# A change to a kernel

A Trainium2 kernel in raw Bass. Each change is traced through the code before it is run; then its result is given, and at the end why.

## The inputs

The reference program's inputs, by name, type and shape:

~~~text
r_x: float32 [1024, 2048]
ids: int32 [1024, 4]
tbl_0: float32 [1000, 4]
tbl_1: float32 [1000000, 4]
tbl_2: float32 [1000, 4]
tbl_3: float32 [1000000, 4]
W_top1: float32 [2560, 512]
b_top1: float32 [512]
W_top2: float32 [512, 256]
b_top2: float32 [256]
W_top3: float32 [256, 1]
L0_rec_er_W1: float32 [2048, 2048]
L0_rec_er_b1: float32 [2048]
L0_rec_er_g1: float32 [2048]
L0_rec_er_be1: float32 [2048]
L0_rec_er_W2: float32 [2048, 2048]
L0_rec_er_b2: float32 [2048]
L0_rec_ei_W1: float32 [2048, 2048]
L0_rec_ei_b1: float32 [2048]
L0_rec_ei_g1: float32 [2048]
L0_rec_ei_be1: float32 [2048]
L0_rec_ei_W2: float32 [2048, 2048]
L0_rec_ei_b2: float32 [2048]
L0_rec_Wq_r: float32 [512, 512]
L0_rec_bq_r: float32 [512]
L0_rec_Wq_i: float32 [512, 512]
L0_rec_bq_i: float32 [512]
L0_rec_Wk_r: float32 [512, 512]
L0_rec_bk_r: float32 [512]
L0_rec_Wk_i: float32 [512, 512]
L0_rec_bk_i: float32 [512]
L0_rec_Wv_r: float32 [512, 512]
L0_rec_bv_r: float32 [512]
L0_rec_Wv_i: float32 [512, 512]
L0_rec_bv_i: float32 [512]
L0_rec_Wo_r: float32 [512, 512]
L0_rec_bo_r: float32 [512]
L0_rec_Wo_i: float32 [512, 512]
L0_rec_bo_i: float32 [512]
L0_rec_int_Wr: float32 [4, 512, 512]
L0_rec_int_Wi: float32 [4, 512, 512]
L0_rec_meas_Mr: float32 [512, 512]
L0_rec_meas_Mi: float32 [512, 512]
L0_rec_post_W: float32 [512, 512]
L0_rec_post_b: float32 [512]
L0_rec_post_g: float32 [512]
L0_rec_post_be: float32 [512]
~~~

## The kernel

This version passes the check below. Parts that the changes do not touch are left out, as marked.

~~~python
from contextlib import ExitStack
import concourse.bass as bass
from concourse import mybir
F32 = mybir.dt.float32
F32R = mybir.dt.float32r
BF16 = mybir.dt.bfloat16
I32 = mybir.dt.int32
U32 = mybir.dt.uint32
ACT = mybir.ActivationFunctionType
ALU = mybir.AluOpType
AX_X = mybir.AxisListType.X
P = 128
B = 1024
IN = 2048
D = 512
NT = 4
H = 8
HD = D // H
BANK = 512
KT = IN // P
DK = D // P
GROUP = 4
CB = 128
CHUNKS = B // CB
TOK = CB * NT
# ... lines 26 to 30 left out
    def sb(self, name, shape, dt=F32):
        return self.ctx.enter_context(self.nc.sbuf_tensor(self.prefix + name, shape, dt))
    def psum(self, name, shape):
        return self.ctx.enter_context(self.nc.psum_tensor(self.prefix + name, shape, F32))
    def sem(self, name):
        return self.ctx.enter_context(self.nc.semaphore(self.prefix + name))
def encoders(nc, io, scratch, keep):
# ... lines 38 to 42 left out
    with ExitStack() as ctx:
# ... lines 44 to 75 left out
        stored = m.sem("stored")
# ... lines 77 to 86 left out
        pre = scratch["pre"]
# ... lines 88 to 106 left out
        def _(pool):
# ... lines 108 to 125 left out
            def store(g):
                for b in range(8):
                    pool.wait_ge(bank_free, 8 * g + 8 + b + 1)
                    pool.dma_start(pre[g, b // 2, :, (b % 2) * HALF:(b % 2 + 1) * HALF],
                                   out_stage[:, b, :]).then_inc(stored, 16)
# ... lines 131 to 136 left out
            pool.wait_ge(stored, 16 * 8 * W1_GROUPS)
# ... lines 138 to 144 left out
            pool.wait_ge(stored, 16 * 8 * GROUPS)
            pool.wait_ge(gathered, 16 * NT * CHUNKS)
        @block.scalar
        def _(act):
            act.sem_inc(bank_free, 8)
            act.wait_ge(consts_in, 48)
            def split_w(g, k):
                act.wait_ge(w_in[k % RING], 16 * (4 * g + k // RING + 1))
                act.activation(w_hi[:, k % RING, :], w_stage[:, k % RING, :],
                               ACT.Identity).then_inc(w_hi_done, 1)
# ... lines 155 to 157 left out
            def split_src(s, k):
                act.activation(src_hi[:, k, :], src_stage[:, k % SLOTS, :], ACT.Identity).then_inc(src_hi_done, 1)
            def evacuate(g, with_stats):
                act.activation(group_bias[:, :], bias[:, bass.ds(g * GROUP, GROUP)], ACT.Copy).then_inc(bias_set, 1)
                act.wait_ge(bias_set, g + 1)
                for b in range(8):
                    act.wait_ge(bank_ready, 8 * g + b + 1)
                    if with_stats:
                        if not isinstance(g, int) or b >= 2:
                            act.wait_ge(summed, 16 * g + 2 * b - 3)
                        act.activation(square[:, b % 2, :], acc[:, b, :], ACT.Square,
                                       bias=group_bias[:, b // 2:b // 2 + 1]).then_inc(squared, 1)
                    if not isinstance(g, int) or g > 0:
                        act.wait_ge(stored, 128 * g)
                    act.activation(out_stage[:, b, :], acc[:, b, :], ACT.Identity,
                                   bias=group_bias[:, b // 2:b // 2 + 1]).then_inc(bank_free, 1)
            def make_h(e, k):
                act.wait_ge(norm_done, KT * e + k + 1)
                act.activation(src_stage[:, k % SLOTS, :], src_stage[:, k % SLOTS, :], ACT.Gelu,
                               scale=ln_g[:, e * KT + k:e * KT + k + 1],
# ... lines 178 to 194 left out
            evacuate(0, True)
            with act.Fori(1, W1_GROUPS) as g:
# ... lines 197 to 200 left out
                evacuate(g, True)
# ... lines 202 to 205 left out
            for e in range(2):
# ... lines 207 to 215 left out
                evacuate(g, False)
                make_h(e, KT - 2)
                make_h(e, KT - 1)
                with act.Fori(g + 1, g + 4) as g:
# ... lines 220 to 223 left out
                    evacuate(g, False)
            for k in range(EARLY, KT):
                split_w_later(GROUPS - 1, k)
            evacuate(GROUPS - 1, False)
        @block.vector
        def _(dve):
            def split_w(g, k):
                dve.wait_ge(w_hi_done, 16 * g + k + 1)
                dve.tensor_tensor(w_lo[:, k % RING, :], w_stage[:, k % RING, :],
                                  w_hi[:, k % RING, :].bitcast(F32), ALU.subtract).then_inc(w_ready, 1)
            def split_src(s, k):
                dve.wait_ge(src_hi_done, KT * s + k + 1)
                dve.tensor_tensor(src_lo[:, k, :], src_stage[:, k % SLOTS, :], src_hi[:, k, :].bitcast(F32),
                                  ALU.subtract).then_inc(src_ready, 1)
            def add_stats(g, e):
                for b in range(8):
                    half = slice((b % 2) * HALF, (b % 2 + 1) * HALF)
                    dve.wait_ge(squared, 8 * g + b + 1)
                    if not isinstance(g, int) or b >= 2:
# ... lines 243 to 246 left out
                    if not isinstance(g, int) or b >= 2:
# ... lines 248 to 250 left out
            def normalise(e, k):
                dve.wait_ge(src_in[k % SLOTS], 16 * (KT // SLOTS * (e + 1) + k // SLOTS + 1))
                dve.tensor_tensor(src_stage[:, k % SLOTS, :], src_stage[:, k % SLOTS, :], stats[:, e, 0, :],
                                  ALU.subtract).then_inc(centred, 1)
# ... lines 255 to 272 left out
            for e in range(2):
# ... lines 274 to 280 left out
                dve.tensor_tensor(stats[:, e, 1, :], both(1), src_stage[:, e, :],
                                  ALU.subtract).then_inc(stats_dve, 1)
# ... lines 283 to 314 left out
        def _(pe):
            def gemm(g, source):
                for k in range(KT):
                    if not isinstance(g, int):
# ... lines 319 to 356 left out
def attention(nc, io, scratch, keep):
# ... lines 358 to 362 left out
    with ExitStack() as ctx:
        m = Mem(nc, ctx, "att_")
        stage = m.sb("stage", [P, 4, D])
# ... lines 366 to 371 left out
        val = m.sb("val", [P, BLK, H, 2, HD])
# ... lines 373 to 379 left out
        out_st = m.sb("out_st", [P, 2, H, P])
# ... lines 381 to 385 left out
        tile_in = [m.sem(f"tile_in{i}") for i in range(4)]
        hi_done = m.sem("hi_done")
# ... lines 388 to 400 left out
        mixed = m.sem("mixed")
        mixed_out = m.sem("mixed_out")
        stored = [m.sem(f"stored{i}") for i in range(2)]
# ... lines 404 to 407 left out
        s_src = scratch["pre"]
        out = scratch["mixed"]
        def w_place(t):
            return t + DK if t < DK else t + 2 * DK
        def s_place(c, t):
            if isinstance(c, int) and c == 0:
                return t if t < DK else t + DK
            return None
        def first(c):
            return isinstance(c, int) and c == 0
# ... lines 418 to 422 left out
        def _(sp):
            sp.sem_inc(stored[0], 16)
            sp.sem_inc(stored[1], 16)
            sp.dma_start(qk_bias[:, :, :], io["b_qk"]).then_inc(w_bias_in, 16)
            sp.dma_start(v_bias[:, :], io["b_v"]).then_inc(w_bias_in, 16)
            def load_w(t):
                sp.wait_ge(split_done, w_place(t) - 3)
                sp.dma_start(stage[:, t % 4, :], io["w_qkv"][t]).then_inc(tile_in[t % 4], 16)
            def load(c, tiles):
                for t in tiles:
# ... lines 433 to 437 left out
                    src = s_src[9 + 4 * e:13 + 4 * e, kt, :, bass.ds(c * CB, CB)].rearrange("n p b -> p n b")
                    sp.dma_start(stage[:, t % 4, :].rearrange("p (n b) -> p n b", n=NT),
                                 src).then_inc(tile_in[t % 4], 16)
            def store(c, blk):
                sp.wait_ge(mixed_out, BLK * c + blk + 1)
                sp.dma_start(out[c, blk], out_st[:, blk % 2, :, :]).then_inc(stored[blk % 2], 16)
# ... lines 444 to 457 left out
            for i in range(2):
                sp.wait_ge(stored[i], 16 * (1 + CHUNKS * BLK // 2))
# ... lines 460 to 463 left out
        def _(act):
            act.sem_inc(bank_free[QI], 1)
            act.sem_inc(bank_free[KI], 1)
            act.wait_ge(w_bias_in, 32)
            act.activation(neg_bias[:, :], qk_bias[:, KI, :], ACT.Identity, scale=-1.0).then_inc(neg_set, 1)
            def split_w(t):
                act.wait_ge(tile_in[t % 4], 16 * (w_place(t) // 4 + 1))
                act.activation(w_hi[:, t // DK, t % DK, :], stage[:, t % 4, :], ACT.Identity).then_inc(hi_done, 1)
            def split_s(c, t):
                if s_place(c, t) is None:
                    act.wait_ge(tile_in[t % 4], 16 * (W_TILES // 4 + 2 * c + t // 4 + 1))
                else:
                    act.wait_ge(tile_in[t % 4], 16 * (s_place(c, t) // 4 + 1))
                act.activation(tokens(s_hi[:, t // DK, t % DK, :]), in_tokens(stage[:, t % 4, :]),
                               ACT.Identity).then_inc(hi_done, 1)
            def evacuate(c, mt):
                act.wait_ge(gemm_ready, 24 * c + 4 * mt + QI + 1)
                if not first(c) or mt >= 2:
                    act.wait_ge(scores_done, 4 * c + mt - 1)
                slot = mt % 2
                for h in range(2):
                    rows = slice(h * HD, (h + 1) * HD)
                    last = act.activation(q[HD:P, slot, h, :], ps[rows, QI, :], ACT.Identity,
                                          bias=qk_bias[rows, QI, mt:mt + 1])
                last.then_inc(bank_free[QI], 1)
                act.wait_ge(gemm_ready, 24 * c + 4 * mt + KI + 1)
                for h in range(2):
                    rows = slice(h * HD, (h + 1) * HD)
                    act.activation(kk[HD:P, slot, h, 0, :], ps[rows, KI, :], ACT.Identity,
                                   bias=qk_bias[rows, KI, mt:mt + 1])
                for h in range(2):
                    rows = slice(h * HD, (h + 1) * HD)
                    last = act.activation(kk[0:HD, slot, h, 1, :], ps[rows, KI, :], ACT.Identity, scale=-1.0,
                                          bias=neg_bias[rows, mt:mt + 1])
                last.then_inc(bank_free[KI], 1)
# ... lines 499 to 508 left out
            def chunk(c, last_chunk):
                evacuate(c, 0)
# ... lines 511 to 513 left out
                for mt in range(1, 4):
                    evacuate(c, mt)
# ... lines 516 to 523 left out
                act.activation(prob[:, :, :, :], prob[:, :, :, :], ACT.Exp, scale=HD ** -0.5).then_inc(exp_done, 1)
# ... lines 525 to 547 left out
        def _(dve):
            dve.sem_inc(bank_free[QR], 1)
            dve.sem_inc(bank_free[KR], 1)
# ... lines 551 to 553 left out
            def split_w(t):
                dve.wait_ge(hi_done, w_place(t) + 1)
                dve.tensor_tensor(w_lo[:, t // DK, t % DK, :], stage[:, t % 4, :],
                                  w_hi[:, t // DK, t % DK, :].bitcast(F32), ALU.subtract).then_inc(split_done, 1)
            def split_s(c, t):
                if s_place(c, t) is None:
                    dve.wait_ge(hi_done, W_TILES + 8 * c + t + 1)
                else:
                    dve.wait_ge(hi_done, s_place(c, t) + 1)
                dve.tensor_tensor(tokens(s_lo[:, t // DK, t % DK, :]), in_tokens(stage[:, t % 4, :]),
                                  tokens(s_hi[:, t // DK, t % DK, :].bitcast(F32)), ALU.subtract).then_inc(split_done, 1)
            def evacuate(c, mt):
                dve.wait_ge(gemm_ready, 24 * c + 4 * mt + QR + 1)
                if not first(c) or mt >= 2:
                    dve.wait_ge(scores_done, 4 * c + mt - 1)
                slot = mt % 2
                for h in range(2):
                    rows = slice(h * HD, (h + 1) * HD)
                    last = dve.tensor_scalar(q[0:HD, slot, h, :], ps[rows, QR, :], qk_bias[rows, QR, mt:mt + 1],
                                             None, ALU.add)
                last.then_inc(bank_free[QR], 1)
                dve.wait_ge(gemm_ready, 24 * c + 4 * mt + KR + 1)
                for h in range(2):
                    rows = slice(h * HD, (h + 1) * HD)
                    dve.tensor_scalar(kk[0:HD, slot, h, 0, :], ps[rows, KR, :], qk_bias[rows, KR, mt:mt + 1],
                                      None, ALU.add)
                for h in range(2):
                    rows = slice(h * HD, (h + 1) * HD)
                    last = dve.tensor_scalar(kk[HD:P, slot, h, 1, :], ps[rows, KR, :], qk_bias[rows, KR, mt:mt + 1],
                                             None, ALU.add)
                last.then_inc(bank_free[KR], 1)
# ... lines 585 to 595 left out
            def out_blk(c, blk):
                dve.wait_ge(mixed, BLK * c + blk + 1)
                dve.wait_ge(stored[blk % 2], 16 * (2 * c + blk // 2 + 1))
                pair = 4 + 2 * (blk % 2)
                dve.tensor_tensor(out_st[:, blk % 2, :, :],
                                  ps[:, pair:pair + 2, :].rearrange("p a (h n) -> p (a h) n", n=P),
                                  v_bias[:, :].unsqueeze(2).broadcast_to([P, H, P]), ALU.add).then_inc(mixed_out, 1)
            def chunk(c, last_chunk):
# ... lines 604 to 606 left out
                evacuate(c, 0)
# ... lines 608 to 610 left out
                for mt in range(1, 4):
                    evacuate(c, mt)
# ... lines 613 to 619 left out
                dve.tensor_tensor(flat, flat, wide_peak, ALU.subtract).then_inc(shifted, 1)
# ... lines 621 to 632 left out
                if not first(c):
                    dve.wait_ge(mixed, BLK * c)
# ... lines 635 to 658 left out
        def _(pe):
# ... lines 660 to 704 left out
            def mix(c, blk):
# ... lines 706 to 716 left out
                last.then_inc(mixed, 1)
# ... lines 718 to 725 left out
                for blk in range(BLK):
                    mix(c, blk)
            chunk(0)
            with pe.Fori(1, CHUNKS) as c:
                chunk(c)
def out_proj(nc, io, scratch, keep, int_w):
    AHEAD = 6
    QB = 32 // NT
    with ExitStack() as ctx:
        m = Mem(nc, ctx, "out_")
        stage = m.sb("stage", [P, 2, DK, TOK])
        w_hi = m.sb("w_hi", [P, 2, DK, D], F32R)
        w_lo = m.sb("w_lo", [P, 2, DK, D], F32R)
# ... lines 739 to 744 stand in the diff
        bias_in = m.sem("bias_in")
        tile_in = [m.sem(f"tile_in{i}") for i in range(2)]
        w_in = [m.sem(f"w_in{i}") for i in range(2)]
        hi_done = m.sem("hi_done")
        split_done = m.sem("split_done")
        ready = m.sem("ready")
        free = m.sem("free")
        stored = [m.sem(f"stored{i}") for i in range(2)]
        int_in = [m.sem(f"int_in{i}") for i in range(2)]
# ... lines 754 to 760 stand in the diff
        @block.sync
        def _(sp):
            sp.dma_start(bias[:, :, :], io["b_o"]).then_inc(bias_in, 16)
            def load(c):
                for r in range(2):
                    if isinstance(c, int) and c == 0:
                        sp.dma_start(w_stage(r), io["w_o"][r]).then_inc(w_in[r], 16)
                    else:
                        sp.wait_ge(split_done, 2 * c + r + 1)
                    for odd in range(2):
                        for blk in range(NT):
# ... lines 772 to 783 stand in the diff
                    sp.wait_ge(int_split, 2 * c + i + 1)
                    sp.dma_start(int_stage[:, i, :, :], io["w_int"][2 * c + i]).then_inc(int_in[i], 16)
                load(c + 1)
                store(c)
            for c in range(AHEAD, CHUNKS - 1):
                load(c + 1)
# ... lines 790 to 805 stand in the diff
                                   ps[:, 4 * r + mt, :].rearrange("p (g n b) -> p n g b", n=NT, b=QB),
                                   ACT.Identity, bias=bias[:, r, mt:mt + 1]).then_inc(free, 1)
            for r in range(2):
                act.wait_ge(w_in[r], 16)
# ... lines 810 to 820 stand in the diff
                dve.wait_ge(hi_done, place(c, r))
                dve.tensor_tensor(x_lo[:, r, :, :], stage[:, r, :, :], x_hi[:, r, :, :].bitcast(F32),
                                  ALU.subtract).then_inc(split_done, 1)
            def split_int(c, i):
                tile = (slice(None), bass.ds(2 * c + i, 1), slice(None), slice(None))
                staged = int_stage[:, i:i + 1, :, :]
                dve.wait_ge(int_in[i], 16 * c + 16)
                dve.tensor_scalar(int_w["hi"][tile], staged, 1.0, None, ALU.mult).then_inc(int_hi, 1)
                dve.wait_ge(int_hi, 2 * c + i + 1)
                dve.tensor_tensor(int_w["lo"][tile], staged, int_w["hi"][tile].bitcast(F32),
                                  ALU.subtract).then_inc(int_split, 1)
            dve.sem_inc(int_split, 2)
            for r in range(2):
                dve.wait_ge(hi_done, place(0, r) - 1)
                dve.tensor_tensor(w_lo[:, r, :, :], w_stage(r), w_hi[:, r, :, :].bitcast(F32),
                                  ALU.subtract).then_inc(split_done, 1)
# ... lines 837 to 849 stand in the diff
                for r in range(2):
                    pe.wait_ge(split_done, place(c, r))
                    for mt in range(DK):
                        pe.wait_ge(free, 8 * c + 4 * r + mt + 1)
                        for kt in range(DK):
                            hi = w_hi[:, r, kt, mt * P:(mt + 1) * P]
                            lo = w_lo[:, r, kt, mt * P:(mt + 1) * P]
                            pe.matmul(ps[:, 4 * r + mt, :], hi, x_hi[:, r, kt, :], start=kt == 0, stop=False)
                            pe.matmul(ps[:, 4 * r + mt, :], hi, x_lo[:, r, kt, :], start=False, stop=False)
                            last = pe.matmul(ps[:, 4 * r + mt, :], lo, x_hi[:, r, kt, :], start=False,
                                             stop=kt == DK - 1)
                        last.then_inc(ready, 1)
            chunk(0)
            with pe.Fori(1, CHUNKS) as c:
                chunk(c)
def interference(nc, io, scratch, keep, int_w):
    RE, IM, NEG = range(3)
# ... lines 867 to 869 left out
    TILES = NT * CHUNKS
    TINY = 1e-36
    ZERO_SQ = 1.0201e-36
    with ExitStack() as ctx:
        m = Mem(nc, ctx, "int_")
        stage = m.sb("stage", [P, 2, 2, D])
        a_hi = m.sb("a_hi", [P, 2, 3, D], F32R)
        a_lo = m.sb("a_lo", [P, 2, 3, D], F32R)
# ... lines 878 to 884 left out
        sup = m.sb("sup", [P, 2, D])
# ... lines 886 to 893 left out
        HALF, HC = B // 2, CHUNKS // 2
        M_TILES = DK // 2
        as_tiles = lambda t: t.rearrange("p a b n -> p (a b) n")
        x_of = lambda part, comp: as_tiles(int_w[part][:, 2 * comp:2 * comp + 2, :, :])
        m_of = lambda part, t: int_w[part][:, 6 + t, :, :]
# ... lines 899 to 901 left out
        tile_in = [m.sem(f"tile_in{i}") for i in range(2)]
        hi_done = m.sem("hi_done")
        w_split = m.sem("w_split")
        a_split = m.sem("a_split")
        neg_done = m.sem("neg_done")
        ready = m.sem("ready")
        free = m.sem("free")
# ... lines 909 to 926 left out
        norm_step = m.sem("norm_step")
        norm_root = m.sem("norm_root")
        sup_scaled = m.sem("sup_scaled")
        stored = m.sem("stored")
        half_in = m.sem("half_in")
        meas_hi = m.sem("meas_hi")
        meas_split = m.sem("meas_split")
        turned = m.sem("turned")
        x_hi_done = m.sem("x_hi_done")
        x_split = m.sem("x_split")
        x_neg = m.sem("x_neg")
        measured = m.sem("measured")
        meas_sq = m.sem("meas_sq")
# ... lines 940 to 946 stand in the diff
        def before(p):
            new = sum(first for q in range(p) for _, _, first in terms(q))
            return new, 2 * p - new
        TERMS = before(N_PAIRS)[1]
        BEGUN = (2, 2, 3, 4)
        def ahead(c, i):
            return (c + 1, i + 1) if i < 3 else (c + 2, 0)
        def first(c):
            return isinstance(c, int) and c == 0
        def exists(c, i):
            return not isinstance(c, int) or NT * (c + 1) + i + 1 < TILES
        def staged(c, n):
            early = isinstance(c, int) and NT * c + n < 2
            return NT * c + n + 1 + (0 if early else W_LOADS)
        @block.sync
# ... lines 962 to 975 stand in the diff
            load(0, 0)
# ... lines 977 to 983 stand in the diff
            for n in (2, 3):
# ... lines 985 to 991 stand in the diff
                    if i == 1 and not first(c):
                        store(c - 1)
# ... lines 994 to 1000 stand in the diff
                chunk(c)
            chunk(CHUNKS - 2)
            load_meas(0)
            load_meas(1)
            sp.wait_ge(ready, TILES)
            sp.wait_ge(stored, 16 * (HC + 1))
            for c in range(HC):
                sp.dma_start(half_sup[:, c, :, :], dst[c]).then_inc(half_in, 16)
            load_meas(2)
            load_meas(3)
            store(CHUNKS - 2)
            store(CHUNKS - 1)
            for mt in range(DK):
                sp.wait_ge(amp_sq, mt + 1)
                sp.dma_start(scratch["amp"][mt], amp[:, mt, :]).then_inc(amp_stored, 16)
            sp.wait_ge(stored, 16 * (CHUNKS + 1))
            sp.wait_ge(amp_stored, 16 * DK)
        @block.gpsimd
        def _(pool):
            nc.gpsimd.memset(quarter[:, :], 0.25).then_inc(quarter_set, 1)
            pool.wait_ge(quarter_set, 1)
            nc.gpsimd.memset(quarter[:, ::NT + 1], 1.0).then_inc(quarter_set, 1)
            pool.wait_ge(quarter_set, 2)
            nc.gpsimd.tensor_tensor(strength[:, :].rearrange("p (c x) -> p c x", c=CHUNKS),
                                    strength[:, :].rearrange("p (c x) -> p c x", c=CHUNKS),
                                    quarter[:, :].unsqueeze(1).broadcast_to([P, CHUNKS, NT * NT]),
                                    ALU.mult).then_inc(quarter_set, 1)
        @block.scalar
        def _(act):
            act.sem_inc(free, NT)
            def split_hi(c, n):
                early = isinstance(c, int) and NT * c + n < 2
# ... lines 1033 to 1042 stand in the diff
                act.wait_ge(ready, NT * c + n + 1)
                act.wait_ge(spent, NT * c + n + 1)
                act.activation(unit[:, :, n, :], ps[:, 2 * n:2 * n + 2, :], ACT.Square).then_inc(squares, 1)
                act.activation(z[:, :, n, :], ps[:, 2 * n:2 * n + 2, :], ACT.Copy).then_inc(free, 1)
            def inverse(c, n):
                act.wait_ge(sq_sum, NT * c + n + 1)
                act.activation(unit[:, 0, n, :], w[:, n, :], ACT.Abs_reciprocal_sqrt).then_inc(rough, 1)
                act.wait_ge(rough, NT * c + n + 1)
                act.activation(unit[:, 1, n, :], unit[:, 0, n, :], ACT.Square).then_inc(rough_sq, 1)
            def begin_weights(c, p):
                act.wait_ge(cosine, N_PAIRS * c + p + 1)
                for a, b, is_first in terms(p):
                    if is_first:
                        act.activation(w[:, b, :], f[:, p % 2, :], ACT.Identity, scale=s_now[:, a, b:b + 1],
                                       bias=s_now[:, b, b:b + 1]).then_inc(begun, 1)
            def norm_squares(c):
                act.wait_ge(spent, NT * c + 2 * NT)
                act.activation(unit[:, :, NT - 1, :], sup[:, :, :], ACT.Square,
# ... lines 1061 to 1064 left out
            def scale_sup(c):
                act.wait_ge(norm_step, 3 * c + 3)
                act.activation(sup[:, :, :], sup[:, :, :], ACT.Identity, scale=norm[:, 3:4]).then_inc(sup_scaled, 1)
            def split_meas(t):
                act.wait_ge(tile_in[t % 2], 16 * ((TILES + W_LOADS) // 2 + t // 2 + 1))
                act.wait_ge(ready, TILES)
                act.activation(m_of("hi", t), stage[:, t % 2, :, :], ACT.Identity).then_inc(meas_hi, 1)
            def x_part(part):
                act.wait_ge(turned, part + 1)
                act.activation(x_of("hi", part), ps[:, 4 * part:4 * part + 4, :], ACT.Identity).then_inc(x_hi_done, 1)
            def negate():
                act.wait_ge(x_hi_done, 2)
                act.activation(x_of("hi", NEG), x_of("hi", IM).bitcast(F32), ACT.Identity,
                               scale=-1.0).then_inc(x_hi_done, 1)
                act.wait_ge(x_split, 2)
                act.activation(x_of("lo", NEG), x_of("lo", IM).bitcast(F32), ACT.Identity,
                               scale=-1.0).then_inc(x_neg, 1)
# ... lines 1082 to 1088 left out
            def chunk(c):
                last = isinstance(c, int) and c == CHUNKS - 1
# ... lines 1091 to 1103 left out
                if last:
                    x_part(IM)
# ... lines 1106 to 1134 left out
            for t in range(W_LOADS):
                act.wait_ge(tile_in[t % 2], 16 * (t // 2 + 2))
                act.activation(w3_hi[:, t, :, :], stage[:, t % 2, :, :], ACT.Identity).then_inc(hi_done, 1)
# ... lines 1138 to 1150 left out
            x_part(RE)
# ... lines 1152 to 1160 left out
        def _(dve):
            dve.sem_inc(spent, NT)
# ... lines 1163 to 1165 left out
                                         op0=ALU.add, op1=ALU.add).then_inc(sq_sum, 1)
            def unit_vector(c, n):
                tile = NT * c + n
                dve.wait_ge(sq_sum, tile + 1)
                dve.tensor_scalar(is_zero[:, n, :], w[:, n, :], ZERO_SQ, 4.0, ALU.is_le,
                                  ALU.mult).then_inc(flagged, 1)
                dve.wait_ge(rough_sq, tile + 1)
                dve.tensor_tensor(w[:, n, :], w[:, n, :], unit[:, 1, n, :], ALU.mult).then_inc(refined, 1)
                dve.wait_ge(refined, 2 * tile + 1)
                dve.scalar_tensor_tensor(out=w[:, n, :], in0=w[:, n, :], scalar=3.0, in1=unit[:, 0, n, :],
                                         op0=ALU.subtract, op1=ALU.mult).then_inc(refined, 1)
                dve.wait_ge(refined, 2 * tile + 2)
                dve.wait_ge(free, tile + NT + 1)
                dve.tensor_tensor(unit[:, :, n, :], z[:, :, n, :],
# ... lines 1180 to 1187 stand in the diff
                                  ALU.subtract).then_inc(meas_split, 1)
            def pair(c, p):
                i, j = PAIRS[p]
                done = N_PAIRS * c + p + 1
                dve.wait_ge(units, NT * c + j + 1)
                if p:
                    dve.wait_ge(cosine, done - 1)
                dve.tensor_tensor(prod[:, :, :], unit[:, :, i, :], unit[:, :, j, :], ALU.mult).then_inc(multiplied, 1)
                dve.wait_ge(flagged, NT * c + j + 1)
                dve.tensor_tensor(either[:, :], is_zero[:, i, :], is_zero[:, j, :], ALU.add).then_inc(either_set, 1)
                dve.wait_ge(multiplied, done)
                if p >= 2:
                    dve.wait_ge(begun, NT * c + before(p - 1)[0])
                dve.tensor_tensor(f[:, p % 2, :], prod[:, 0, :], prod[:, 1, :], ALU.add).then_inc(dotted, 1)
# ... lines 1202 to 1215 left out
            def apply(c, n, terms_done):
                dve.wait_ge(weighted, TERMS * c + terms_done)
                out = z[:, :, n, :]
                if n == 0:
                    dve.wait_ge(stored, 16 * c + 16)
                    out = sup[:, :, :]
                dve.tensor_tensor(out, z[:, :, n, :], w[:, n, :].unsqueeze(1).broadcast_to([P, 2, D]),
                                  ALU.mult).then_inc(spent if n == 0 else applied, 1)
                if n:
                    dve.wait_ge(applied, 3 * c + n)
                    dve.wait_ge(spent, NT * c + NT + n)
                    dve.tensor_tensor(sup[:, :, :], sup[:, :, :], z[:, :, n, :], ALU.add).then_inc(spent, 1)
# ... lines 1228 to 1230 left out
            def norm_refine(c):
# ... lines 1232 to 1235 left out
                dve.scalar_tensor_tensor(out=norm[:, 3:4], in0=norm[:, 3:4], scalar=3.0, in1=norm[:, 2:3],
                                         op0=ALU.subtract, op1=ALU.mult).then_inc(norm_step, 1)
            def x_rest(part):
                dve.wait_ge(x_hi_done, part + 1)
                dve.tensor_tensor(x_of("lo", part), ps[:, 4 * part:4 * part + 4, :],
                                  x_of("hi", part).bitcast(F32), ALU.subtract).then_inc(x_split, 1)
            def chunk(c):
                last = isinstance(c, int) and c == CHUNKS - 1
# ... lines 1244 to 1258 left out
                if last:
                    x_rest(IM)
# ... lines 1261 to 1292 left out
            for t in range(W_LOADS):
                dve.wait_ge(hi_done, t + 3)
                dve.tensor_tensor(w3_lo[:, t, :, :], stage[:, t % 2, :, :], w3_hi[:, t, :, :].bitcast(F32),
                                  ALU.subtract).then_inc(w_split, 1)
# ... lines 1297 to 1308 left out
            x_rest(RE)
# ... lines 1310 to 1314 left out
                dve.tensor_tensor(amp[:, mt, :], amp[:, mt, :], im_sq[:, mt % 2, :], ALU.add).then_inc(amp_sq, 1)
        @block.tensor
        def _(pe):
            def weights(n, part, kt):
                if n < 3:
                    t = n * 4 + part * 2 + kt // 2
                    return int_w["hi"][:, t, kt % 2, :], int_w["lo"][:, t, kt % 2, :]
                return w3_hi[:, part * 2 + kt // 2, kt % 2, :], w3_lo[:, part * 2 + kt // 2, kt % 2, :]
            with pe.Fori(0, CHUNKS) as c:
                for n in range(NT):
                    R, I = ps[:, 2 * n, :], ps[:, 2 * n + 1, :]
                    pe.wait_ge(a_split, NT * c + n + 1)
                    pe.wait_ge(free, NT * c + n + 1)
# ... lines 1328 to 1333 stand in the diff
                            cols = slice(kt * CB, (kt + 1) * CB)
                            hi, lo = a_hi[:, n % 2, comp, cols], a_lo[:, n % 2, comp, cols]
                            for out, part in outs:
                                wh, wl = weights(n, part, kt)
                                pe.matmul(out, hi, wh, start=comp == RE and kt == 0, stop=False)
                                pe.matmul(out, hi, wl, start=False, stop=False)
                                last = pe.matmul(out, lo, wh, start=False, stop=comp != RE and kt == DK - 1)
                    last.then_inc(ready, 1)
            pe.wait_ge(half_in, 16 * HC)
            for part in (RE, IM):
                pe.wait_ge(free, TILES + 2 * part + 2)
                for kt in range(DK):
                    for c in range(HC):
                        last = pe.transpose(ps[:, 4 * part + kt, c * P:(c + 1) * P],
                                            half_sup[:, c, part, kt * P:(kt + 1) * P], keep["ident"][:, :])
                last.then_inc(turned, 1)
            for mt in range(DK):
# ... lines 1351 to 1353 left out
                for bank, wt, comp in ((real, 0, RE), (imag, M_TILES, RE), (imag, 0, IM), (real, M_TILES, NEG)):
                    if comp == NEG:
                        pe.wait_ge(x_neg, 1)
                    else:
                        pe.wait_ge(x_split, comp + 1)
                    pe.wait_ge(meas_split, wt + M_TILES)
                    for kt in range(DK):
                        cols = slice(mt * P, (mt + 1) * P)
                        hi, lo = m_of("hi", wt + kt // 2)[:, kt % 2, cols], m_of("lo", wt + kt // 2)[:, kt % 2, cols]
                        x_hi, x_lo = x_of("hi", comp)[:, kt, :], x_of("lo", comp)[:, kt, :]
                        pe.matmul(ps[:, bank, :], hi, x_hi, start=comp == RE and kt == 0, stop=False)
                        pe.matmul(ps[:, bank, :], hi, x_lo, start=False, stop=False)
                        last = pe.matmul(ps[:, bank, :], lo, x_hi, start=False, stop=comp != RE and kt == DK - 1)
                    if comp != RE:
                        last.then_inc(measured, 1)
def head(nc, io, scratch, keep):
    HALF = B // 2
    HC = HALF // CB
    RE, IM, NEG = range(3)
# ... lines 1373 to 1375 left out
    with ExitStack() as ctx:
# ... lines 1377 to 1380 left out
        sup = m.sb("sup", [P, HC, 2, D])
# ... lines 1382 to 1430 left out
        stored = m.sem("stored")
        block = ctx.enter_context(nc.Block())
        src, top_part, out = scratch["sup"], scratch["pre"], io["out"]
        T_AMP, T_Z, T_H1 = 0, DK, 2 * DK
        @block.sync
        def _(sp):
# ... lines 1437 to 1440 left out
            for c in range(HC):
                sp.dma_start(sup[:, c, :, :], src[HC + c]).then_inc(sup_in, 16)
            for i, t in enumerate(W_ORDER):
# ... lines 1444 to 1446 left out
                if i == 1:
                    sp.dma_start(amp[:, :, :], scratch["amp"].rearrange("k p b -> p k b")).then_inc(amp_in, 16)
# ... lines 1449 to 1451 left out
            for hb in range(2):
                sp.wait_ge(top3_out, hb + 1)
                sp.dma_start(out[hb], y[0:1, hb, :]).then_inc(stored, 16)
            sp.wait_ge(stored, 32)
        @block.gpsimd
        def _(pool):
            nc.gpsimd.memset(mean_w[:, :], 1.0 / D).then_inc(mean_set, 1)
            for hb in range(2):
                for mt in range(DK):
                    pool.wait_ge(var, 4 * hb + 1)
                    nc.gpsimd.tensor_tensor(act_a[:, mt, :], act_a[:, mt, :], stat[:, 0, :],
                                            ALU.subtract).then_inc(centred, 1)
        @block.scalar
        def _(act):
            def split_w(i):
                act.wait_ge(w_in[i % 2], 16 * (i // 2 + 1))
                w = 2 * W_ORDER[i]
                act.activation(w_hi[:, w:w + 2, :], w_stage[:, i % 2, :, :], ACT.Identity).then_inc(w_hi_done, 1)
            def x_part(part):
                act.wait_ge(turned, part + 1)
                act.activation(x_hi[:, part, :, :], ps[:, 4 * part:4 * part + 4, :], ACT.Identity).then_inc(x_hi_done, 1)
            def negate():
                act.wait_ge(x_hi_done, 2)
                act.activation(x_hi[:, NEG, :, :], x_hi[:, IM, :, :].bitcast(F32), ACT.Identity,
                               scale=-1.0).then_inc(x_hi_done, 1)
                act.wait_ge(x_split, 2)
                act.activation(x_lo[:, NEG, :, :], x_lo[:, IM, :, :].bitcast(F32), ACT.Identity,
                               scale=-1.0).then_inc(x_neg, 1)
# ... lines 1480 to 1487 left out
            def amplitude(hb, mt):
# ... lines 1489 to 1496 left out
                act.activation(c_hi[:, mt, :], amp[:, mt, :], ACT.Identity).then_inc(c_hi_done, 1)
            def post(hb):
                for mt in range(DK):
                    act.wait_ge(posted, 4 * hb + mt + 1)
                    act.activation(act_a[:, mt, :], ps[:, 4 + mt, :], ACT.Identity,
# ... lines 1502 to 1507 left out
            def z(hb):
                for mt in range(DK):
                    act.wait_ge(normed, 4 * hb + mt + 1)
                    act.activation(act_a[:, mt, :], act_a[:, mt, :], ACT.Gelu, scale=bias[:, 1, mt:mt + 1],
                                   bias=bias[:, 2, mt:mt + 1]).then_inc(gelu, 1)
                    act.wait_ge(gelu, 4 * hb + mt + 1)
                    act.activation(c_hi[:, mt, :], act_a[:, mt, :], ACT.Identity).then_inc(c_hi_done, 1)
# ... lines 1515 to 1526 left out
            x_part(RE)
            x_part(IM)
# ... lines 1529 to 1560 left out
        def _(dve):
            def split_w(i):
                dve.wait_ge(w_hi_done, i + 1)
                w = 2 * W_ORDER[i]
                dve.tensor_tensor(w_lo[:, w:w + 2, :], w_stage[:, i % 2, :, :],
                                  w_hi[:, w:w + 2, :].bitcast(F32), ALU.subtract).then_inc(w_split, 1)
            def x_part(part):
                dve.wait_ge(x_hi_done, part + 1)
                dve.tensor_tensor(x_lo[:, part, :, :], ps[:, 4 * part:4 * part + 4, :],
                                  x_hi[:, part, :, :].bitcast(F32), ALU.subtract).then_inc(x_split, 1)
# ... lines 1571 to 1573 left out
            def split_c(hb, before, mt, x):
                dve.wait_ge(c_hi_done, 12 * hb + before + mt + 1)
                dve.tensor_tensor(c_lo[:, mt, :], x[:, mt, :], c_hi[:, mt, :].bitcast(F32),
                                  ALU.subtract).then_inc(c_split, 1)
# ... lines 1578 to 1585 left out
            def variance(hb):
# ... lines 1587 to 1591 left out
                dve.tensor_tensor(stat[:, 1, :], ps[:, 5, :], stat[:, 2, :], ALU.subtract).then_inc(var, 1)
# ... lines 1593 to 1604 left out
            def top1_out(hb):
# ... lines 1606 to 1609 left out
                for mt in range(DK):
                    dve.wait_ge(c_hi_done, 12 * hb + T_H1 + mt + 1)
                    dve.scalar_tensor_tensor(out=c_lo[:, mt, :], in0=act_b[:, mt, :], scalar=0.0,
                                             in1=c_hi[:, mt, :].bitcast(F32), op0=ALU.max,
                                             op1=ALU.subtract).then_inc(c_split, 1)
            x_part(RE)
            x_part(IM)
# ... lines 1617 to 1640 left out
        def _(pe):
# ... lines 1642 to 1646 left out
            def turn(part):
                for kt in range(DK):
                    for c in range(HC):
                        last = pe.transpose(ps[:, 4 * part + kt, c * P:(c + 1) * P],
                                            sup[:, c, part, kt * P:(kt + 1) * P], keep["ident"][:, :])
                last.then_inc(turned, 1)
            def measure(mt, steps):
# ... lines 1654 to 1656 left out
                order = ((real, MEAS_R, RE), (imag, MEAS_I, RE), (imag, MEAS_R, IM), (real, MEAS_I, NEG))
                for step in steps:
                    bank, w, comp = order[step]
                    if comp == NEG:
                        pe.wait_ge(x_neg, 1)
                    pe.wait_ge(w_split, 4 if w == MEAS_R else 6)
                    for kt in range(DK):
                        last = product(bank, w + kt, slice(mt * P, (mt + 1) * P), x_hi[:, comp, kt, :],
                                       x_lo[:, comp, kt, :], comp == RE and kt == 0, comp != RE and kt == DK - 1)
                    if comp != RE:
# ... lines 1667 to 1699 left out
            turn(RE)
            turn(IM)
# ... lines 1702 to 1704 left out
            means(0)
            measure(1, range(4))
            measure(2, range(4))
            top_1(0)
            measure(3, range(2))
            top_2(0)
            top_3(0)
            measure(3, range(2, 4))
            post(1)
            means(1)
            top_1(1)
            top_2(1)
            top_3(1)
def build(nc, io):
# ... lines 1719 to 1725 stand in the diff
    with ExitStack() as ctx:
        m = Mem(nc, ctx, "keep_")
        keep = {
            "ident": m.sb("ident", [P, P]),
            "ids": m.sb("ids", [P, CHUNKS, NT], I32),
            "strength": m.sb("strength", [P, CHUNKS * NT * NT]),
        }
        encoders(nc, io, scratch, keep)
        attention(nc, io, scratch, keep)
        with ExitStack() as later:
            w = Mem(nc, later, "int_")
            int_w = {part: w.sb("w_" + part, [P, 12, 2, D], F32R) for part in ("hi", "lo")}
            out_proj(nc, io, scratch, keep, int_w)
            interference(nc, io, scratch, keep, int_w)
        head(nc, io, scratch, keep)
def kernel(**inputs):
# ... lines 1742 to 1775 left out
    io = {name: nc.dram_tensor(name, a.shape, mybir.dt.from_np(a.dtype), kind="ExternalInput").ap()
          for name, a in arrays.items()}
    y = nc.dram_tensor("y", (2, 1, B // 2), F32, kind="ExternalOutput").ap()
# ... lines 1779 to 1782 left out
~~~

## The check

Each version is built for the chip and then run in the instruction-level simulator with its race detector on. The run must end, and the outputs must be finite and agree with the reference within bounds. A version can fail by a data race, a semaphore race, a deadlock, NaN or inf, wrong values, a read of memory that it has not written, or a refusal by the build. The simulator fills memory that was never written with NaN and refuses most reads of bytes that still belong to an earlier tile.

## Change 1, to the kernel above

~~~diff
--- before.py
+++ after.py
@@ -739,6 +739,7 @@
         x_hi = m.sb("x_hi", [P, 2, DK, TOK], F32R)
         x_lo = m.sb("x_lo", [P, 2, DK, TOK], F32R)
         out_st = m.sb("out_st", [P, 2, NT, DK, CB])
+        im_st = m.sb("im_st", [P, 2, NT, DK, CB], F32R)
         int_stage = m.sb("int_stage", [P, 2, 2, D])
         bias = m.sb("bias", [P, 2, DK])
         ps = m.psum("ps", [P, 8, BANK])
@@ -754,7 +755,9 @@
         int_hi = m.sem("int_hi")
         int_split = m.sem("int_split")
         block = ctx.enter_context(nc.Block())
-        src, dst = scratch["mixed"], scratch["attn"]
+        src, dst, dst_im = scratch["mixed"], scratch["attn"], scratch["attn_im"]
+        im_hi = m.sem("im_hi")
+        im_lo = m.sem("im_lo")
         w_stage = lambda r: out_st[:, r, :, :, :].rearrange("p n k b -> p n (k b)")
         def place(c, r):
             return 2 * (r + 1) if isinstance(c, int) and c == 0 else 2 * c + r + 3
@@ -772,12 +775,16 @@
                             sp.dma_start(stage[odd * HD:(odd + 1) * HD, r, :, blk * P:(blk + 1) * P],
                                          src[c, blk, r * HD:(r + 1) * HD, odd::2, :]).then_inc(tile_in[r], 16)
             def store(c):
-                for r in range(2):
-                    sp.wait_ge(free, 8 * c + 4 * r + 12)
-                    sp.dma_start(dst[c, r].rearrange("n p x -> p n x"),
-                                 out_st[:, r, :, :, :].rearrange("p n k b -> p n (k b)")).then_inc(stored[r], 16)
+                sp.wait_ge(free, 8 * c + 12)
+                sp.dma_start(dst[c].rearrange("n p x -> p n x"),
+                             out_st[:, 0, :, :, :].rearrange("p n k b -> p n (k b)")).then_inc(stored[0], 16)
+                sp.wait_ge(im_lo, c + 2)
+                for part in range(2):
+                    sp.dma_start(dst_im[c, part].rearrange("n p x -> p n x"),
+                                 im_st[:, part, :, :, :].rearrange("p n k b -> p n (k b)")).then_inc(stored[1], 16)
             sp.sem_inc(stored[0], 16)
-            sp.sem_inc(stored[1], 16)
+            sp.sem_inc(stored[1], 32)
+            sp.sem_inc(im_lo, 1)
             load(0)
             with sp.Fori(0, AHEAD) as c:
                 for i in range(2):
@@ -790,16 +797,23 @@
                 store(c)
             store(CHUNKS - 1)
             for r in range(2):
-                sp.wait_ge(stored[r], 16 * (CHUNKS + 1))
+                sp.wait_ge(stored[r], 16 * (r + 1) * (CHUNKS + 1))
         @block.scalar
         def _(act):
             act.sem_inc(free, 8)
             act.wait_ge(bias_in, 16)
+            def split_im(c):
+                act.wait_ge(stored[1], 32 * (c + 1))
+                act.wait_ge(free, 8 * c + 16)
+                act.activation(im_st[:, 0, :, :, :], out_st[:, 1, :, :, :], ACT.Identity).then_inc(im_hi, 1)
             def split_x(c, r):
                 act.wait_ge(tile_in[r], 128 * (c + 1))
                 act.activation(x_hi[:, r, :, :], stage[:, r, :, :], ACT.Identity).then_inc(hi_done, 1)
             def evacuate(c, r):
-                act.wait_ge(stored[r], 16 * (c + 1))
+                if r == 0:
+                    act.wait_ge(stored[0], 16 * (c + 1))
+                else:
+                    act.wait_ge(im_lo, c + 1)
                 for mt in range(DK):
                     act.wait_ge(ready, 8 * c + 4 * r + mt + 1)
                     act.activation(out_st[:, r, :, mt, :].rearrange("p n (g b) -> p n g b", b=QB),
@@ -810,11 +824,14 @@
                 act.activation(w_hi[:, r, :, :], w_stage(r), ACT.Identity).then_inc(hi_done, 1)
                 split_x(0, r)
             with act.Fori(0, CHUNKS - 1) as c:
-                for r in range(2):
-                    evacuate(c, r)
-                    split_x(c + 1, r)
+                evacuate(c, 0)
+                split_x(c + 1, 0)
+                evacuate(c, 1)
+                split_x(c + 1, 1)
+                split_im(c)
             for r in range(2):
                 evacuate(CHUNKS - 1, r)
+            split_im(CHUNKS - 1)
         @block.vector
         def _(dve):
             def split_x(c, r):
@@ -837,13 +854,20 @@
                 split_x(0, r)
             for r in range(2):
                 split_int(0, r)
+            def split_im(c):
+                dve.wait_ge(im_hi, c + 1)
+                dve.tensor_tensor(im_st[:, 1, :, :, :], out_st[:, 1, :, :, :], im_st[:, 0, :, :, :].bitcast(F32),
+                                  ALU.subtract).then_inc(im_lo, 1)
             with dve.Fori(1, AHEAD) as c:
                 for r in range(2):
                     split_x(c, r)
                     split_int(c, r)
+                split_im(c - 1)
             for c in range(AHEAD, CHUNKS):
                 for r in range(2):
                     split_x(c, r)
+                split_im(c - 1)
+            split_im(CHUNKS - 1)
         @block.tensor
         def _(pe):
             def chunk(c):
@@ -940,7 +964,8 @@
         amp_sq = m.sem("amp_sq")
         amp_stored = m.sem("amp_stored")
         block = ctx.enter_context(nc.Block())
-        src, dst = scratch["attn"], scratch["sup"]
+        src, src_im, dst = scratch["attn"], scratch["attn_im"], scratch["sup"]
+        im_in = [m.sem(f"im_in{i}") for i in range(2)]
         strength = keep["strength"]
         def terms(p):
             return [(a, b, all(b not in q for q in PAIRS[:p])) for a, b in (PAIRS[p], PAIRS[p][::-1])]
@@ -962,14 +987,17 @@
         def _(sp):
             sp.sem_inc(stored, 16)
             def load(c, n):
-                sp.dma_start(stage[:, n % 2, :, :], src[c, :, n].rearrange("r p x -> p r x")
-                             ).then_inc(tile_in[n % 2], 16)
+                sp.dma_start(stage[:, n % 2, RE, :], src[c, n]).then_inc(tile_in[n % 2], 16)
+                if not isinstance(c, int) or NT * c + n >= 2:
+                    sp.wait_ge(ready, NT * c + n - 1)
+                sp.dma_start(a_hi[:, n % 2, IM, :], src_im[c, 0, n]).then_inc(im_in[n % 2], 16)
+                sp.dma_start(a_lo[:, n % 2, IM, :], src_im[c, 1, n]).then_inc(im_in[n % 2], 16)
             def store(c):
                 sp.wait_ge(sup_scaled, c + 1)
                 sp.dma_start(dst[c], sup[:, :, :]).then_inc(stored, 16)
             def load_meas(t):
                 if t < 2:
-                    sp.wait_ge(neg_done, TILES)
+                    sp.wait_ge(a_split, TILES)
                 else:
                     sp.wait_ge(meas_split, t - 1)
                 sp.dma_start(stage[:, t % 2, :, :], io["w_head"][t]).then_inc(tile_in[t % 2], 16)
@@ -977,7 +1005,7 @@
             load(0, 1)
             for t in range(W_LOADS):
                 if t < 2:
-                    sp.wait_ge(neg_done, t + 1)
+                    sp.wait_ge(a_split, t + 1)
                 else:
                     sp.wait_ge(w_split, t - 1)
                 sp.dma_start(stage[:, t % 2, :, :], io["w_int"][12 + t]).then_inc(tile_in[t % 2], 16)
@@ -985,7 +1013,7 @@
                 sp.wait_ge(w_split, n + 1)
                 load(0, n)
             for n in range(3):
-                sp.wait_ge(neg_done, NT + n - 1)
+                sp.wait_ge(a_split, NT + n - 1)
                 load(1, n)
             def chunk(c):
                 for i in range(4):
@@ -994,7 +1022,7 @@
                     if not isinstance(c, int) or NT * (c + 1) + i + 3 < TILES:
                         n = (i + 3) % NT
                         d = c + 1 + (i + 3) // NT
-                        sp.wait_ge(neg_done, NT * d + n - 1)
+                        sp.wait_ge(a_split, NT * d + n - 1)
                         load(d, n)
             chunk(0)
             with sp.Fori(1, CHUNKS - 2) as c:
@@ -1033,10 +1061,10 @@
                 act.wait_ge(tile_in[n % 2], 16 * (2 * c + n // 2 + 1 + (0 if early else W_LOADS // 2)))
                 if not early:
                     act.wait_ge(ready, NT * c + n - 1)
-                act.activation(a_hi[:, n % 2, 0:2, :], stage[:, n % 2, :, :], ACT.Identity).then_inc(hi_done, 1)
-                act.activation(a_hi[:, n % 2, NEG, :], stage[:, n % 2, IM, :], ACT.Identity, scale=-1.0)
+                act.activation(a_hi[:, n % 2, RE, :], stage[:, n % 2, RE, :], ACT.Identity).then_inc(hi_done, 1)
             def split_neg(c, n):
-                act.wait_ge(a_split, NT * c + n + 1)
+                act.wait_ge(im_in[n % 2], 32 * (2 * c + n // 2 + 1))
+                act.activation(a_hi[:, n % 2, NEG, :], a_hi[:, n % 2, IM, :].bitcast(F32), ACT.Identity, scale=-1.0)
                 act.activation(a_lo[:, n % 2, NEG, :], a_lo[:, n % 2, IM, :].bitcast(F32), ACT.Identity,
                                scale=-1.0).then_inc(neg_done, 1)
             def take(c, n):
@@ -1180,8 +1208,8 @@
                                   w[:, n, :].unsqueeze(1).broadcast_to([P, 2, D]), ALU.mult).then_inc(units, 1)
             def split_lo(c, n):
                 dve.wait_ge(hi_done, staged(c, n))
-                dve.tensor_tensor(a_lo[:, n % 2, 0:2, :], stage[:, n % 2, :, :],
-                                  a_hi[:, n % 2, 0:2, :].bitcast(F32), ALU.subtract).then_inc(a_split, 1)
+                dve.tensor_tensor(a_lo[:, n % 2, RE, :], stage[:, n % 2, RE, :],
+                                  a_hi[:, n % 2, RE, :].bitcast(F32), ALU.subtract).then_inc(a_split, 1)
             def split_meas(t):
                 dve.wait_ge(meas_hi, t + 1)
                 dve.tensor_tensor(m_of("lo", t), stage[:, t % 2, :, :], m_of("hi", t).bitcast(F32),
@@ -1328,6 +1356,8 @@
                     if n == 3:
                         pe.wait_ge(w_split, W_LOADS)
                     for comp, outs in ((RE, ((R, 0), (I, 1))), (IM, ((I, 0),)), (NEG, ((R, 1),))):
+                        if comp == IM:
+                            pe.wait_ge(im_in[n % 2], 32 * (2 * c + n // 2 + 1))
                         if comp == NEG:
                             pe.wait_ge(neg_done, NT * c + n + 1)
                         for kt in range(DK):
@@ -1719,7 +1749,8 @@
     scratch = {
         "pre": nc.dram_tensor("pre", (17, GROUP, P, B), F32).ap(),
         "mixed": nc.dram_tensor("mixed", (CHUNKS, NT, P, H, P), F32).ap(),
-        "attn": nc.dram_tensor("attn", (CHUNKS, 2, NT, P, DK * CB), F32).ap(),
+        "attn": nc.dram_tensor("attn", (CHUNKS, NT, P, DK * CB), F32).ap(),
+        "attn_im": nc.dram_tensor("attn_im", (CHUNKS, 2, NT, P, DK * CB), F32R).ap(),
         "amp": nc.dram_tensor("amp", (DK, P, B // 2), F32).ap(),
         "sup": nc.dram_tensor("sup", (CHUNKS, P, 2, D), F32).ap(),
     }
~~~

### Trace

1. Hunks in order.
 - `out_proj` buffers: adds `im_st`, [128,2,4,4,128] F32R, 16384 B per partition.
 - Names: adds `dst_im`, semaphores `im_hi` and `im_lo`.
 - SP `store`: half 0 goes by `free` and `stored[0]`. Half 1 waits `im_lo` for `c + 2`, then sends two DMAs on `stored[1]`. Start values are `stored[1]` 32 and `im_lo` 1.
 - Tail wait scales by `(r + 1)`.
 - ACT: adds `split_im`; `evacuate(c, 1)` now waits on `im_lo`; loop unrolled over r.
 - DVE: adds `split_im(c)`, placed at the end of each loop trip as `split_im(c - 1)`.
 - `interference`: adds `src_im`, `im_in`; `load` now DMAs into `a_hi`/`a_lo` slot IM; the `neg_done` waits of SP become `a_split`.
 - ACT `split_hi`/`split_neg` and DVE `split_lo` cover RE only, with NEG made from the loaded IM.
 - PE: wait on `im_in` before IM.
 - DRAM: `attn` loses one dimension; `attn_im` is added as F32R.

2. Space in `out_proj`. `int_w` is 2 x 12*2*512*4 = 98304 B. `stage`, `w_hi`, `w_lo`, `x_hi`, `x_lo`, `out_st` are 16384 each, 98304 together. `int_stage` is 8192, `bias` 32, and `keep` 512 + 128 + 512 = 1152. The old total is 205984 and the new one is 222368. The Trainium skill's SBUF page gives 224 KiB = 229376 active, and about 208 KiB = 212992 once descriptor scratch is taken. The new total is under the first figure by 7008 and over the second by 9376.

3. Does the passing kernel tell which limit applies? In `interference`, `int_w` 98304, `stage` 8192, `a_hi` and `a_lo` 24576, and `w3_hi`/`w3_lo` at four tiles each, 32768, make 163840. `sup` is 4096 and `keep` 1152. `z` and `unit` are indexed [:, 2, NT, 512], so 32768 if fp32; `w` is 8192 and `prod` 4096 likewise. That reaches 214144, already above 212992 before `f`, `either` and `is_zero`. The declarations of `z`, `unit`, `w` and `prod` are left out, so dtype and aliasing are not certain, but the count leans towards a limit that also admits 222368. The space question stays open as a secondary risk.

4. ACT side of `out_proj`, c = 0. `evacuate(0, 1)` waits `im_lo` 1, met by SP's `sem_inc(im_lo, 1)`. It raises `free` to 8 + 8 = 16, which meets `act.wait_ge(free, 8 * c + 16)`. `stored[1]` starts at 32, so the first write of `im_st` goes ahead and `im_hi` becomes 1. For c = 1, `stored[1]` must be 64, which means both DMAs of chunk 0 landed. The full count is needed and no later pair can be in flight, so the shared semaphore is sound.

5. DVE side, by hand. Before the loop it does `split_int(0, 0)` and `split_int(0, 1)`, each waiting `int_in[i]` for 16*0 + 16 = 16. The first trip, c = 1, runs in this order: `split_x(1, 0)`, `split_int(1, 0)`, `split_x(1, 1)`, `split_int(1, 1)`, `split_im(0)`. `split_int(1, 0)` contains `dve.wait_ge(int_in[i], 16 * c + 16)`, so it needs `int_in[0]` at 32.

6. Who brings `int_in[0]` to 32? The only increment is SP's `sp.dma_start(int_stage[:, i, :, :], io["w_int"][2 * c + i]).then_inc(int_in[i], 16)`, once per trip per i. Trip 0 gives 16. Trip 1 gives 32. So SP must enter trip 1 before DVE can pass `split_int(1, 0)`.

7. Can SP leave trip 0? Its `int_split` waits are for 1 and 2, met by `dve.sem_inc(int_split, 2)`. `load(1)` waits `split_done` for 3 and 4. These are met by the two weight splits and the two `split_x(0, r)`, four increments in all. Then `store(0)` waits `free` 12, met by `evacuate(0, 0)`. After that comes `sp.wait_ge(im_lo, c + 2)`, which is `im_lo` 2.

8. `im_lo` has two sources: SP's initial 1, and `split_im` on DVE. The value 2 needs `split_im(0)`. That instruction sits behind `split_int(1, 0)` and `split_int(1, 1)` on the same DVE stream, and a wait there holds all that follows. SP trip 0 therefore waits for DVE, and DVE waits for a DMA that SP issues only in trip 1. The cycle is closed, and no timing opens it.

9. Could the old code have had the same cycle? The old `store(0)` waited only on `free` 12 and 16, raised by ACT from `ready`, whose PE work needs `split_x(0, r)`. None of it lies behind `split_int(1, ...)`. The new `im_lo` wait is what ties SP to DVE's later position.

10. The other engines cannot help. ACT may finish `evacuate(0, 1)`, `split_x(1, r)` and `split_im(0)`, giving `im_hi` = 1. It then needs `stored[0]` at 32 and, for chunk 1's second half, `im_lo` at 2. The first can arrive and the second cannot.

11. Trips outside the prefetch range: for c from 7 up, DVE has no `split_int`, so `split_im(c - 1)` follows `split_x` alone and `store` could be served. The last trip calls `split_im(7)` after the loop, giving `im_lo` 9 = 7 + 2, and the tail asks `stored[1]` for 32*9 = 288 = 32 + 8*32. The counts balance, but the run does not get there.

12. `interference`, first trips. `load(0, 0)` and `load(0, 1)` skip the `ready` wait; `load(0, 2)` needs `ready` 1, that is, tile 0 multiplied. Tile 0 needs `a_split` 1, `im_in[0]` 32 and `neg_done` 1, all from loads already issued. Loading tile 7 needs `ready` 6; tile 5 needs `free` 6 = 4 + two takes, available. Loading tile 10 needs `ready` 9, hence the take of tile 4 and `spent` 5 from `apply(0, 0)`, whose `stored` 16 is set at the start. For a middle trip c, i = 0 needs `ready` 4c + 6, which reaches back to store(c - 2), already issued. No cycle shows in the printed lines.

13. Does the IM DMA overwrite live data? Tile T waits `ready` T - 1, so tile T - 2 on the same parity is multiplied. PE had waited `neg_done` for it, so ACT's reads of IM are over too. `im_in` reaches 32*(2c + n//2 + 1) per tile, and at most one pair per parity is outstanding. For tile 31, 32*16 = 512 matches 16 pairs.

14. Operands: `attn_im` and `im_st` are both F32R, so the DMA does not cast. `tensor_tensor` reads SBUF with start partition 0 throughout. `dst_im[c, part]` and `im_st[:, part]` are both [128, 4, 512] after rearrangement. These are legal.

15. Weighing: the cycle of steps 5 to 8 occurs on every schedule in the first chunk. A build refusal over space would come earlier if 212992 were the bound, but the passing block's apparent size speaks against that. The forecast is a deadlock between SP's `im_lo` wait and DVE's `int_in` wait.

Verdict before the run: it deadlocks (chance of passing: 3 in 100).

### Result

The version was refused by the build.

~~~text
ValueError: only gpsimd can initiate dmas that cast (dtypes that differ, or float32r to float32r), but attempted to cast in_=AP(tensor=SBTensorHandle(name='out_im_st', shape=VecI64([128, 2, 4, 4, 128]), dtype=dt.float32r, base_partition=0, manual_sbuf_range=None, manual_base_name=None, donated_from=None), offset=0, ap=[[4096, 128], [512, 4], [1, 512]], const_val=None, runtime_checks=(), dep_tracking_offset=None) to out=AP(tensor=DRamTensorHandle(name='attn_im', shape=VecI64([8, 2, 4, 128, 512]), dtype=dt.float32r, base_partition=0, manual_sbuf_range=None, manual_base_name=None, donated_from=None), offset=RuntimeValue(val=BinaryOp(left=RuntimeValue(val=RegisterHandles(handles=(RegisterHandle(name="SP_SP___fori_6623_i_snap_6626", engine=SP),)), min_val=0, max_val=5, guaranteed_mod_val=0, out_of_modulus=1), right=RuntimeValue(val=524288, min_val=524288, max_val=524288, guaranteed_mod_val=0,
  line 1769, in build: out_proj(nc, io, scratch, keep, int_w)
  line 764, in out_proj: @block.sync
  line 794, in _: store(c)
  line 783, in store: sp.dma_start(dst_im[c, part].rearrange("n p x -> p n x"),
~~~

## Trying a fix

The message, cut inside the offset, refuses SP's store: `im_st` and `attn_im` are both float32r, and that pair counts as a cast, which only gpsimd may start. The F32R declaration of `attn_im` and the `sp.dma_start` of `im_st` in `store` set it off. The same slip stands in `interference`, where SP loads F32R slots of `a_hi` and `a_lo`. The store can move plain bits, an F32 view into an F32 scratch. The loads belong on Pool, so the matmul operands are still written as F32R. Each then waits `ready` for `NT * c + n - 1`. Behind the refusal lies the cycle of steps 5 to 8: `split_im(c - 1)` has to precede `split_int(c, r)` on DVE.

~~~diff
--- before.py
+++ after.py
@@ -782,5 +782,6 @@
                 for part in range(2):
                     sp.dma_start(dst_im[c, part].rearrange("n p x -> p n x"),
-                                 im_st[:, part, :, :, :].rearrange("p n k b -> p n (k b)")).then_inc(stored[1], 16)
+                                 im_st[:, part, :, :, :].bitcast(F32).rearrange("p n k b -> p n (k b)")
+                                 ).then_inc(stored[1], 16)
             sp.sem_inc(stored[0], 16)
             sp.sem_inc(stored[1], 32)
@@ -860,8 +861,8 @@
                                   ALU.subtract).then_inc(im_lo, 1)
             with dve.Fori(1, AHEAD) as c:
+                split_im(c - 1)
                 for r in range(2):
                     split_x(c, r)
                     split_int(c, r)
-                split_im(c - 1)
             for c in range(AHEAD, CHUNKS):
                 for r in range(2):
@@ -989,8 +990,4 @@
             def load(c, n):
                 sp.dma_start(stage[:, n % 2, RE, :], src[c, n]).then_inc(tile_in[n % 2], 16)
-                if not isinstance(c, int) or NT * c + n >= 2:
-                    sp.wait_ge(ready, NT * c + n - 1)
-                sp.dma_start(a_hi[:, n % 2, IM, :], src_im[c, 0, n]).then_inc(im_in[n % 2], 16)
-                sp.dma_start(a_lo[:, n % 2, IM, :], src_im[c, 1, n]).then_inc(im_in[n % 2], 16)
             def store(c):
                 sp.wait_ge(sup_scaled, c + 1)
@@ -1054,4 +1051,14 @@
                                     quarter[:, :].unsqueeze(1).broadcast_to([P, CHUNKS, NT * NT]),
                                     ALU.mult).then_inc(quarter_set, 1)
+            def load_im(c, n):
+                if not isinstance(c, int) or NT * c + n >= 2:
+                    pool.wait_ge(ready, NT * c + n - 1)
+                pool.dma_start(a_hi[:, n % 2, IM, :], src_im[c, 0, n]).then_inc(im_in[n % 2], 16)
+                pool.dma_start(a_lo[:, n % 2, IM, :], src_im[c, 1, n]).then_inc(im_in[n % 2], 16)
+            for n in range(NT):
+                load_im(0, n)
+            with pool.Fori(1, CHUNKS) as c:
+                for n in range(NT):
+                    load_im(c, n)
         @block.scalar
         def _(act):
@@ -1751,5 +1758,5 @@
         "mixed": nc.dram_tensor("mixed", (CHUNKS, NT, P, H, P), F32).ap(),
         "attn": nc.dram_tensor("attn", (CHUNKS, NT, P, DK * CB), F32).ap(),
-        "attn_im": nc.dram_tensor("attn_im", (CHUNKS, 2, NT, P, DK * CB), F32R).ap(),
+        "attn_im": nc.dram_tensor("attn_im", (CHUNKS, 2, NT, P, DK * CB), F32).ap(),
         "amp": nc.dram_tensor("amp", (DK, P, B // 2), F32).ap(),
         "sup": nc.dram_tensor("sup", (CHUNKS, P, 2, D), F32).ap(),
~~~

The store joins two F32 views, and both casting loads start on gpsimd. `split_im(c - 1)` needs only `im_hi` at c, which ACT gives without DVE's trip c, so SP gets `im_lo` and enters trip c. Pool has no other work after the masks, and `ready` guards each slot as before. The build got past the `out_proj` allocations, so 222368 B seems to fit. Remaining risks are the left-out order of `split_neg` on ACT and the simulator's treatment of the F32 to F32R DMA. Chance of passing: 77 in 100.

The patched version passed the check.

The pass shows that the builder takes the mended store and loads and that the run ends with right values. Neither fault was tested alone, and the patched version was not run on a chip. The patch cures both. "Each then waits `ready`" holds only from tile 2 on. `split_im(c - 1)` need not stand before `split_x(c, 0)`: between that call and `split_int(c, 0)` it would break the cycle too, though this was not tried. By the dtype rule the loads could also stay on SP through F32 views.

## Why change 1 failed

The rule stands in the refusal and in the Trainium skill's DMA page: a float32r source is read as float32, so a float32r destination always casts, and a cast is for GpSimd only. Before the change the printed DMAs whose tiles are declared in printed lines moved float32 tiles, and ACT and DVE wrote the float32r ones.

The second rule concerns waits: one wait on an engine's stream holds all that stands behind it. The old `store(c)` waited on nothing that DVE does behind the waits of `split_int(c + 1, r)`, which kept SP free to enter its next trip.

On a chip. The build refuses this version, so no program exists and nothing reaches a chip.

The trace in hindsight. Step 14 went wrong. It said "`attn_im` and `im_st` are both F32R, so the DMA does not cast", assuming that equal dtypes mean a plain copy. It did not look at the dtypes of the two loads in `interference` either.

Steps 5 to 8 hold on a recount. The fault they found is real in the lines, but no run showed it, since a refusal comes before any wait executes. The patched version removes it by moving `split_im(c - 1)` to the head of the trip. Step 15 ranked it first because step 14 had closed the dtype question wrongly.

Step 11 names the wrong bound. DVE's last loop is `for c in range(AHEAD, CHUNKS)` with `AHEAD = 6`, so its trips have no `split_int` from c = 6 up, not from 7. The counts of that step stand.

Steps 2 and 3 left space open. The patched version keeps `im_st` at 16384 bytes per partition and passes, so 222368 fits.

To carry over. When a change routes a float32r tile through a DMA from SP or ACT, check each side's declared dtype: float32r on both sides still counts as a cast there, and so do any two dtypes that differ. For a store, a float32 view of the SBUF side and a float32 DRAM tensor keep it a plain copy; a load that must write float32r can be issued from gpsimd.
